# A change to a kernel

A Trainium2 kernel in Tile for eight cores. Each change is traced through the code before it is run; then its result is given, and at the end why.

## The reference

~~~python
import numpy as np
import jax
import jax.numpy as jnp
def _softmax(x, axis=-1):
    return jax.nn.softmax(x, axis=axis)
def _gelu(x):
    return jax.nn.gelu(x, approximate=True)
def _silu(x):
    return jax.nn.silu(x)
def _sigmoid(x):
    return jax.nn.sigmoid(x)
def _layernorm(x, axis=-1, eps=1e-5):
    m = jnp.mean(x, axis=axis, keepdims=True)
    v = jnp.var(x, axis=axis, keepdims=True)
    return (x - m) / jnp.sqrt(v + eps)
def _scatter_add(tgt, idx, src, axis=0):
    return tgt.at[idx].add(src)
def _segment_sum(src, seg, n):
    return jax.ops.segment_sum(src, seg, n)
kernel_name = 'mk_conv_seq_d1_conv_nchw1024_6e6e71'
def setup_float32(seed: int = 0):
    np.random.seed(seed)
    _w = jnp.asarray
    def _rec_inputs():
        import jax
        import jax.numpy as jnp
        _gk = jax.random.key(0)
        x = -0.000125 + 0.9999 * jax.random.normal(jax.random.fold_in(_gk, 1), (32, 1024, 32, 32), jnp.float32)
        return x
    x = _rec_inputs()
    def _L0_conv_setup():
        import jax, jax.numpy as jnp
        import numpy as np
        HPLANES = 256
        def _maxpool2(x):
            B, C, H, W = x.shape
            return x.reshape(B, C, H // 2, 2, W // 2, 2).max(axis=(3, 5))
        key = jax.random.key(0)
        ks = jax.random.split(key, 5)
        B, C, H, W = (32, 1024, 32, 32)
        hp = HPLANES
        std = 0.01
        return {'x': jax.random.normal(ks[0], (B, C, H, W), jnp.float32), 'theta_w': jax.random.normal(ks[1], (hp, C), jnp.float32) * std, 'theta_b': jnp.zeros((hp,), jnp.float32), 'phi_w': jax.random.normal(ks[2], (hp, C), jnp.float32) * std, 'phi_b': jnp.zeros((hp,), jnp.float32), 'g_w': jax.random.normal(ks[3], (hp, C), jnp.float32) * std, 'g_b': jnp.zeros((hp,), jnp.float32), 'z_w': jax.random.normal(ks[4], (C, hp), jnp.float32) * std, 'z_b': jnp.zeros((C,), jnp.float32)}
    _L0_conv_all = _L0_conv_setup()
    _L0_conv_in = {k: v for k, v in _L0_conv_all.items() if k in ('theta_w', 'theta_b', 'phi_w', 'phi_b', 'g_w', 'g_b', 'z_w', 'z_b', )}
    del _L0_conv_all
    return {
        "x": x,
        "L0_conv_theta_w": _L0_conv_in["theta_w"],
        "L0_conv_theta_b": _L0_conv_in["theta_b"],
        "L0_conv_phi_w": _L0_conv_in["phi_w"],
        "L0_conv_phi_b": _L0_conv_in["phi_b"],
        "L0_conv_g_w": _L0_conv_in["g_w"],
        "L0_conv_g_b": _L0_conv_in["g_b"],
        "L0_conv_z_w": _L0_conv_in["z_w"],
        "L0_conv_z_b": _L0_conv_in["z_b"],
    }
def reference_float32(x, L0_conv_theta_w, L0_conv_theta_b, L0_conv_phi_w, L0_conv_phi_b, L0_conv_g_w, L0_conv_g_b, L0_conv_z_w, L0_conv_z_b):
    import jax
    import jax.numpy as jnp
    def _L0_conv_ref(x, theta_w, theta_b, phi_w, phi_b, g_w, g_b, z_w, z_b):
        import jax, jax.numpy as jnp
        import numpy as np
        HPLANES = 256
        def _maxpool2(x):
            B, C, H, W = x.shape
            return x.reshape(B, C, H // 2, 2, W // 2, 2).max(axis=(3, 5))
        B, C, H, W = x.shape
        hp = theta_w.shape[0]
        q = jnp.einsum('bchw,dc->bdhw', x, theta_w) + theta_b[None, :, None, None]
        q = q.reshape(B, hp, H * W)
        xpool = _maxpool2(x)
        k = jnp.einsum('bchw,dc->bdhw', xpool, phi_w) + phi_b[None, :, None, None]
        k = k.reshape(B, hp, -1)
        v = jnp.einsum('bchw,dc->bdhw', xpool, g_w) + g_b[None, :, None, None]
        v = v.reshape(B, hp, -1)
        qk = jnp.einsum('bdn,bdm->bnm', q, k) * hp ** (-0.5)
        p = jax.nn.softmax(qk, axis=-1)
        vp = jnp.einsum('bdm,bnm->bdn', v, p)
        vp = vp.reshape(B, hp, H, W)
        out = jnp.einsum('bdhw,cd->bchw', vp, z_w) + z_b[None, :, None, None]
        return out + x
    def _gn(v, G=32, eps=1e-5):
        B_, C_, H_, W_ = v.shape
        g = v.reshape(B_, G, C_ // G, H_, W_)
        m = jnp.mean(g, axis=(2, 3, 4), keepdims=True)
        s = jnp.var(g, axis=(2, 3, 4), keepdims=True)
        return ((g - m) / jnp.sqrt(s + eps)).reshape(v.shape)
    def _ln_c(v, eps=1e-6):
        m = jnp.mean(v, axis=1, keepdims=True)
        s = jnp.var(v, axis=1, keepdims=True)
        return (v - m) / jnp.sqrt(s + eps)
    def _ln_t(v, eps=1e-5):
        m = jnp.mean(v, axis=-1, keepdims=True)
        s = jnp.var(v, axis=-1, keepdims=True)
        return (v - m) / jnp.sqrt(s + eps)
    def _to_tokens(v):
        B_, C_, H_, W_ = v.shape
        return v.reshape(B_, C_, H_ * W_).transpose(0, 2, 1)
    def _from_tokens(t, like):
        B_, C_, H_, W_ = like.shape
        return t.transpose(0, 2, 1).reshape(B_, C_, H_, W_)
    x = _L0_conv_ref(x, L0_conv_theta_w, L0_conv_theta_b, L0_conv_phi_w, L0_conv_phi_b, L0_conv_g_w, L0_conv_g_b, L0_conv_z_w, L0_conv_z_b)
    return x
_drawn_inputs = setup_float32
def setup_float32(seed=0):
    import zlib
    import numpy as np
    out = dict(_drawn_inputs(seed))
    spreads = {'L0_conv_theta_b': (0.0, 0.8),
     'L0_conv_phi_b': (0.0, 0.8),
     'L0_conv_g_b': (0.0, 0.467),
     'L0_conv_z_b': (0.0, 0.1)}
    factors = {'L0_conv_theta_w': 8.0, 'L0_conv_phi_w': 8.0}
    for name, (base, spread) in spreads.items():
        noise = np.random.default_rng([zlib.crc32(name.encode()), seed]).standard_normal(out[name].shape)
        drawn = base * np.exp(spread * noise) if base else spread * noise
        out[name] = jnp.asarray(drawn.astype(out[name].dtype))
    for name, factor in factors.items():
        out[name] = (out[name] * factor).astype(out[name].dtype)
    return out
def setup_inputs():
    return {k: jnp.asarray(v).astype(jnp.bfloat16) for k, v in setup_float32(0).items()}
def reference(**inputs):
    out = reference_float32(**{k: v.astype(jnp.float32) for k, v in inputs.items()})
    return jax.tree.map(lambda v: v.astype(jnp.bfloat16), out)
~~~

## The kernel

This version passes the check below.

~~~python
from concourse import mybir, bass
from concourse.libnrt import PhysicalAddress, logical_to_physical_core_id
from concourse.kernels.custom_comms.operand import get_peer_info
from concourse.masks import make_identity
ET = mybir.EngineType
AF = mybir.ActivationFunctionType
ALU = mybir.AluOpType
AX = mybir.AxisListType
BF = mybir.dt.bfloat16
F32 = mybir.dt.float32
NSLOT = 5
NL = 4
P = 128
NJ = 8
def input_shard_spec():
    return {}
def nslots(r):
    return 2 if r == 0 else (5 if r <= 2 else 4)
def batch_of(r, s):
    if s == 4:
        return 29 + r
    return (4 * r + 28) % 32 + s
def out_order():
    order = []
    for s in range(NSLOT):
        for j in range(NJ):
            for r in range(8):
                if s < nslots(r):
                    order.append((r, s, j))
    own = [(0, 0, j) for j in range(3)]
    return own + [o for o in order if o not in own]
def kernel(tc, ins, outs):
    nc = tc.nc
    out = outs[0]
    x = ins["x"]
    W = {k: ins["L0_conv_%s_w" % k] for k in ("theta", "phi", "g", "z")}
    B = {k: ins["L0_conv_%s_b" % k] for k in ("theta", "phi", "g", "z")}
    pid = nc.partition_id()
    with (
        tc.sbuf_pool(name="const", bufs=1) as cp,
        tc.sbuf_pool(name="xs", bufs=5) as xp_pool,
        tc.sbuf_pool(name="land", bufs=1) as lp,
        tc.sbuf_pool(name="work", bufs=2) as wk,
        tc.psum_pool(name="ps", bufs=2) as ps,
    ):
        land = {(r, l): lp.tile([P, 1024], BF, name="land_%d_%d" % (r, l)) for r in range(1, 8) for l in range(NL)}
        ident = cp.tile([P, P], BF, name="ident")
        make_identity(nc, ident[:])
        warm = cp.tile([P, 512], BF, name="warm")
        nc.vector.memset(warm[:], 0.0)
        stage = xp_pool.tile([P, 4, 2, 1024], BF, tag="xt", name="stage")
        for i, k in enumerate(("theta", "phi", "g")):
            nc.sync.dma_start(out=stage[:, i], in_=W[k].rearrange("(t p) c -> p t c", p=P))
        bias16 = cp.tile([P, 16], BF, name="bias16")
        nc.vector.memset(bias16[:, 6:8], 0.0)
        with nc.allow_non_contiguous_dma(reason="bias vectors, a value per partition"):
            for i, k in enumerate(("theta", "phi", "g")):
                nc.scalar.dma_start(out=bias16[:, 2 * i : 2 * i + 2], in_=B[k].rearrange("(t p) -> p t", p=P))
            nc.scalar.dma_start(out=bias16[:, 8:16], in_=B["z"].rearrange("(t p) -> p t", p=P))
        xt = []
        base = (pid * 4 + 28) % 32
        for s in range(NSLOT):
            t = xp_pool.tile([P, 8, 1024], BF, tag="xt", name="xt%d" % s)
            xt.append(t)
            if s >= 2:
                nc.vector.memset(t[:].rearrange("p c n -> p (c n)").bitcast(mybir.dt.uint32), 0)
            bidx = base + s if s < 4 else 29 + pid
            if s == 4:
                cond = (pid >= 1) & (pid <= 2)
                bidx = 30 + (pid == 2)
            elif s >= 2:
                cond = pid != 0
            else:
                cond = None
            src = x[bass.ds(bidx, 1)].rearrange("b (k p) h w -> p (b k) (h w)", p=P)
            step = 2
            for c in range(0, 8, step):
                kw = {} if cond is None else dict(cond=cond)
                nc.sync.dma_start(out=t[:, c : c + step, :], in_=src[:, c : c + step, :], **kw)
            if s == 0:
                nc.sync.dma_start(out=stage[:, 3].rearrange("p t (u d) -> p (t u) d", d=256), in_=W["z"].rearrange("(t p) d -> p t d", p=P))
        bias = cp.tile([P, 16], F32, name="bias")
        nc.vector.tensor_copy(bias[:], bias16[:])
        tb = cp.tile([P, 2], F32, name="tb")
        nc.vector.tensor_scalar(tb[:], bias[:, 0:2], 1.0 / 16.0, None, op0=ALU.mult)
        pb, gb, zb = bias[:, 2:4], bias[:, 4:6], bias[:, 8:16]
        for i in range(8):
            wp = ps.tile([P, 512], F32, tag="s", name="wp")
            nc.tensor.matmul(wp[:], warm[:, 0:128], warm[:], start=True, stop=True)
        wT = {}
        for i, k in enumerate(("theta", "phi", "g")):
            wT[k] = cp.tile([P, 8, 256], BF, name="wT_" + k)
            for h in range(2):
                tp = ps.tile([P, 4, 256], BF, tag="pt", name="tp")
                for c in range(4):
                    for t in range(2):
                        nc.tensor.transpose(tp[:, c, t * P : (t + 1) * P], stage[:, i, t, (4 * h + c) * P : (4 * h + c + 1) * P], ident[:])
                if h == 0:
                    nc.vector.tensor_copy(wT[k][:, 4 * h : 4 * h + 4], tp[:])
                else:
                    nc.scalar.copy(wT[k][:, 4 * h : 4 * h + 4], tp[:])
        zT = cp.tile([P, 2, 1024], BF, name="zT")
        def transpose_z():
            zn = stage[:, 3].rearrange("p t (u d) -> p (t u) d", d=256)
            for t in range(2):
                tp = ps.tile([P, 8, P], BF, tag="pt", name="tp")
                for u in range(8):
                    nc.tensor.transpose(tp[:, u], zn[:, u, t * P : (t + 1) * P], ident[:])
                if t == 0:
                    nc.vector.tensor_copy(zT[:, t].rearrange("p (u c) -> p u c", u=8), tp[:])
                else:
                    nc.scalar.copy(zT[:, t].rearrange("p (u c) -> p u c", u=8), tp[:])
        for s in range(NSLOT):
            t = xt[s]
            row = wk.tile([P, 8, 512], BF, tag="row", name="row", bufs=1)
            xq = wk.tile([P, 8, 256], BF, tag="xq", name="xq")
            q = wk.tile([P, 2, 1024], BF, tag="q", name="q")
            kk = wk.tile([P, 2, 256], BF, tag="kk", name="kk")
            vT = wk.tile([P, 2, 256], BF, tag="vT", name="vT")
            for c in range(0, 8, 2):
                xv = t[:, c : c + 2].rearrange("p c (h a w) -> p (c h) a w", a=2, w=32)
                rv = row[:, c : c + 2].rearrange("p c (h w) -> p (c h) w", w=32)
                nc.vector.tensor_tensor(rv, xv[:, :, 0], xv[:, :, 1], op=ALU.max)
                pv = row[:, c : c + 2].rearrange("p c (n a) -> p (c n) a", a=2)
                nc.vector.tensor_tensor(xq[:, c : c + 2].rearrange("p c n -> p (c n)"), pv[:, :, 0], pv[:, :, 1], op=ALU.max)
            kp = ps.tile([P, 2, 256], F32, tag="s", name="kp")
            vp_ = ps.tile([P, 2, 256], F32, tag="s", name="vps")
            def q_part(nh, chunks, qps):
                for c in chunks:
                    for d in range(2):
                        nc.tensor.matmul(qps[d][:], wT["theta"][:, c, d * P : (d + 1) * P], t[:, c, nh * 512 : (nh + 1) * 512], start=(c == 0), stop=(c == 7))
            def q_out(nh, qps):
                for d in range(2):
                    nc.scalar.activation(q[:, d, nh * 512 : (nh + 1) * 512], qps[d][:], AF.Identity, bias=tb[:, d : d + 1], scale=1.0 / 16.0)
            qps = [ps.tile([P, 512], F32, tag="mm", name="qps", bufs=4) for _ in range(2)]
            for c in range(8):
                q_part(0, [c], qps)
                for d in range(2):
                    nc.tensor.matmul(kp[:, d], wT["phi"][:, c, d * P : (d + 1) * P], xq[:, c], start=(c == 0), stop=(c == 7), skip_group_check=True)
                for m in range(2):
                    nc.tensor.matmul(vp_[:, m], xq[:, c, m * P : (m + 1) * P], wT["g"][:, c], start=(c == 0), stop=(c == 7), skip_group_check=True)
            for d in range(2):
                nc.scalar.activation(kk[:, d], kp[:, d], AF.Identity, bias=pb[:, d : d + 1], scale=1.0)
            q_out(0, qps)
            nc.vector.tensor_copy(vT[:], vp_[:])
            pT = wk.tile([P, 2, 1024], BF, tag="pT", name="pT")
            vv = wk.tile([P, 2, 1024], BF, tag="vv", name="vv")
            for nh in range(2):
                if nh == 1:
                    qps = [ps.tile([P, 512], F32, tag="mm", name="qps", bufs=4) for _ in range(2)]
                    q_part(1, range(8), qps)
                    q_out(1, qps)
                    if s == 0:
                        pass
                ptp = [ps.tile([P, 512], F32, tag="pt", name="ptp") for _ in range(2)]
                for pr in range(2):
                    sp = ps.tile([P, 2, 256], F32, tag="s", name="sp")
                    pe = wk.tile([P, 2, 256], BF, tag="pe", name="pe", bufs=3)
                    st = wk.tile([P, 8], F32, tag="st", name="st", bufs=4)
                    for i in range(2):
                        n0 = nh * 512 + (pr * 2 + i) * P
                        for d in range(2):
                            nc.tensor.matmul(sp[:, i], q[:, d, n0 : n0 + P], kk[:, d], start=(d == 0), stop=(d == 1), skip_group_check=True)
                    nc.vector.tensor_reduce(st[:, 0:2], sp[:], axis=AX.X, op=ALU.max, negate=True)
                    for i in range(2):
                        nc.scalar.activation(pe[:, i], sp[:, i], AF.Exp, bias=st[:, i : i + 1], scale=1.0, accum_out=st[:, 2 + i : 3 + i])
                    nc.vector.reciprocal(st[:, 4:6], st[:, 2:4])
                    for i in range(2):
                        dg = wk.tile([P, P], BF, tag="dg", name="dg", bufs=4)
                        nc.vector.tensor_scalar(dg[:], ident[:], st[:, 4 + i : 5 + i], None, op0=ALU.mult)
                        nn = (pr * 2 + i) * P
                        for m in range(2):
                            nc.tensor.matmul(ptp[m][:, nn : nn + P], pe[:, i, m * P : (m + 1) * P], dg[:], start=True, stop=True, skip_group_check=True)
                if s == 0 and nh == 0:
                    pass
                nc.vector.tensor_copy(pT[:, 0, nh * 512 : (nh + 1) * 512], ptp[0][:])
                nc.scalar.copy(pT[:, 1, nh * 512 : (nh + 1) * 512], ptp[1][:])
                for d in range(2):
                    vps = ps.tile([P, 512], F32, tag="mm", name="vps2", bufs=4)
                    for m in range(2):
                        nc.tensor.matmul(vps[:], vT[:, m, d * P : (d + 1) * P], pT[:, m, nh * 512 : (nh + 1) * 512], start=(m == 0), stop=(m == 1))
                    nc.scalar.activation(vv[:, d, nh * 512 : (nh + 1) * 512], vps[:], AF.Identity, bias=gb[:, d : d + 1], scale=1.0)
                if s == 0 and nh == 0:
                    transpose_z()
                if s == 0:
                    z_stage(nc, ps, zT, vv, t, zb, [(ct, nh) for ct in range(8)])
            if s != 0:
                z_stage(nc, ps, zT, vv, t, zb, [(ct, nh) for ct in range(8) for nh in range(2)])
        def chunk_parts(s, j):
            if s == 0:
                nh, c = j // 4, (j % 4) * 2
                return [xt[0][:, c + u, nh * 512 : (nh + 1) * 512] for u in range(2)]
            return [xt[s][:, j]]
        def out_view(b, s, j):
            o = out[b].rearrange("(k p) h w -> p k (h w)", p=P)
            if s == 0:
                nh, c = j // 4, (j % 4) * 2
                return o[:, c : c + 2, nh * 512 : (nh + 1) * 512]
            return o[:, j]
        def own_view(s, j):
            if s == 0:
                nh, c = j // 4, (j % 4) * 2
                return xt[0][:, c : c + 2, nh * 512 : (nh + 1) * 512]
            return xt[s][:, j]
        def peer(arm, rank):
            lg = arm.logical - arm.logical % 8 + rank
            return PhysicalAddress.from_phys(logical_to_physical_core_id(lg, arm.node_id_4), node_id=arm.node_id_4)
        lands = [land[r, l][:] for r in range(1, 8) for l in range(NL)]
        with tc.collective(replica_groups=[list(range(8))], shared_outs=lands, sems=8 * NL) as cc:
            recv = {(r, l): cc.sems[(r - 1) * NL + l] for r in range(1, 8) for l in range(NL)}
            credit = cc.sems[7 * NL :]
            for arm in tc.SwitchCoreId([ET.Pool, ET.SP], n=128):
                me = arm.logical % 8
                if me == 0:
                    cc.wait_entry_barrier(synchronizes=lands)
                    for r, s, j in out_order():
                        b = batch_of(r, s)
                        if r == 0:
                            nc.sync.dma_start(out=out_view(b, s, j), in_=own_view(s, j))
                            continue
                        g = s * NJ + j
                        l = g % NL
                        pa = peer(arm, r)
                        n = len(chunk_parts(s, j)) * bin(get_peer_info(pa, arm.pa).peer_dma_mask).count("1")
                        cc.wait_inc(recv[r, l], n, acquire=[land[r, l][:]])
                        lv = land[r, l][:]
                        if s == 0:
                            lv = lv.rearrange("p (u n) -> p u n", u=2)
                        nc.sync.dma_start(out=out_view(b, s, j), in_=lv)
                        if g + NL < nslots(r) * NJ:
                            pi = get_peer_info(arm.pa, pa)
                            one = pi.peer_dma_mask & -pi.peer_dma_mask
                            cc.remote_sem_update(credit[l], pid=pi.peer_pid, routing_id=pi.peer_routing_id, dma_engine_mask=one, release=[land[r, l][:]])
                else:
                    pi = get_peer_info(arm.pa, peer(arm, 0))
                    for g in range(nslots(me) * NJ):
                        s, j = g // NJ, g % NJ
                        l = g % NL
                        if g >= NL:
                            cc.wait_inc(credit[l], 1, block_collective=True)
                        parts = chunk_parts(s, j)
                        w = 1024 // len(parts)
                        for u, part in enumerate(parts):
                            cc.remote_dma(land[me, l][:, u * w : (u + 1) * w], part, remote_sem=recv[me, l], pid=pi.peer_pid, routing_id=pi.peer_routing_id, dma_engine_mask=pi.peer_dma_mask)
def z_stage(nc, ps, zT, vv, t, zb, pieces):
    for ct, nh in pieces:
        op = ps.tile([P, 512], F32, tag="mm", name="op", bufs=4)
        ns = slice(nh * 512, (nh + 1) * 512)
        for d in range(2):
            nc.tensor.matmul(op[:], zT[:, d, ct * P : (ct + 1) * P], vv[:, d, ns], start=(d == 0), stop=(d == 1))
        nc.vector.scalar_tensor_tensor(t[:, ct, ns], op[:], zb[:, ct : ct + 1], t[:, ct, ns], op0=ALU.add, op1=ALU.add)
~~~

## The check

Each version is built for the chip and then run in the instruction-level simulator with its race detector on. The run must end, and the outputs must be finite and agree with the reference within bounds. A version can fail by a data race, a semaphore race, a deadlock, NaN or inf, wrong values, a read of memory that it has not written, or a refusal by the build. The simulator fills memory that was never written with NaN and refuses most reads of bytes that still belong to an earlier tile. Tile gives a tile its slot at its first write; tiles of one tag take their slots in the order in which the code first writes them, while other ready work may be reordered; a deadlock over slots is found when the kernel is built.

## Change 1, to the kernel above

~~~diff
--- before.py
+++ after.py
@@ -12,6 +12,7 @@
 NL = 4
 P = 128
 NJ = 8
+OWN_FIRST = 3
 def input_shard_spec():
     return {}
 def nslots(r):
@@ -21,14 +22,18 @@
         return 29 + r
     return (4 * r + 28) % 32 + s
 def out_order():
-    order = []
-    for s in range(NSLOT):
-        for j in range(NJ):
-            for r in range(8):
-                if s < nslots(r):
-                    order.append((r, s, j))
-    own = [(0, 0, j) for j in range(3)]
-    return own + [o for o in order if o not in own]
+    first = [(0, 0, j) for j in range(OWN_FIRST)]
+    for j in range(NJ):
+        for r in range(8):
+            if (r, 0, j) not in first:
+                first.append((r, 0, j))
+    rest = []
+    for r in range(8):
+        n = (nslots(r) - 1) * NJ
+        for i in range(n):
+            pos = (i + 0.5) / n if r else 0.2 + 0.7 * (i + 0.5) / n
+            rest.append((pos, r, 1 + i // NJ, i % NJ))
+    return first + [(r, s, j) for _, r, s, j in sorted(rest)]
 def kernel(tc, ins, outs):
     nc = tc.nc
     out = outs[0]
@@ -38,199 +43,274 @@
     pid = nc.partition_id()
     with (
         tc.sbuf_pool(name="const", bufs=1) as cp,
-        tc.sbuf_pool(name="xs", bufs=5) as xp_pool,
+        tc.sbuf_pool(name="xs", bufs=1) as xp_pool,
         tc.sbuf_pool(name="land", bufs=1) as lp,
         tc.sbuf_pool(name="work", bufs=2) as wk,
         tc.psum_pool(name="ps", bufs=2) as ps,
     ):
         land = {(r, l): lp.tile([P, 1024], BF, name="land_%d_%d" % (r, l)) for r in range(1, 8) for l in range(NL)}
+        lands = [land[r, l][:] for r in range(1, 8) for l in range(NL)]
         ident = cp.tile([P, P], BF, name="ident")
         make_identity(nc, ident[:])
-        warm = cp.tile([P, 512], BF, name="warm")
-        nc.vector.memset(warm[:], 0.0)
-        stage = xp_pool.tile([P, 4, 2, 1024], BF, tag="xt", name="stage")
-        for i, k in enumerate(("theta", "phi", "g")):
-            nc.sync.dma_start(out=stage[:, i], in_=W[k].rearrange("(t p) c -> p t c", p=P))
-        bias16 = cp.tile([P, 16], BF, name="bias16")
-        nc.vector.memset(bias16[:, 6:8], 0.0)
-        with nc.allow_non_contiguous_dma(reason="bias vectors, a value per partition"):
-            for i, k in enumerate(("theta", "phi", "g")):
-                nc.scalar.dma_start(out=bias16[:, 2 * i : 2 * i + 2], in_=B[k].rearrange("(t p) -> p t", p=P))
-            nc.scalar.dma_start(out=bias16[:, 8:16], in_=B["z"].rearrange("(t p) -> p t", p=P))
-        xt = []
-        base = (pid * 4 + 28) % 32
-        for s in range(NSLOT):
-            t = xp_pool.tile([P, 8, 1024], BF, tag="xt", name="xt%d" % s)
-            xt.append(t)
-            if s >= 2:
-                nc.vector.memset(t[:].rearrange("p c n -> p (c n)").bitcast(mybir.dt.uint32), 0)
-            bidx = base + s if s < 4 else 29 + pid
-            if s == 4:
-                cond = (pid >= 1) & (pid <= 2)
-                bidx = 30 + (pid == 2)
-            elif s >= 2:
-                cond = pid != 0
+        xt = [xp_pool.tile([P, 8, 1024], BF, name="xt%d" % s) for s in range(NSLOT)]
+        for s in (2, 3):
+            nc.gpsimd.memset(xt[s][:].rearrange("p c n -> p (c n)").bitcast(mybir.dt.uint32), 0)
+        engines = {ET.PE, ET.Activation, ET.DVE, ET.SP}
+        with tc.manual_schedule(engines=engines):
+            compute(tc, nc, ins, W, B, x, pid, cp, wk, ps, xt, ident)
+        exchange(tc, nc, out, xt, land, lands)
+def compute(tc, nc, ins, W, B, x, pid, cp, wk, ps, xt, ident):
+    warm = cp.tile([P, 512], BF, name="warm")
+    nc.vector.memset(warm[:], 0.0)
+    stage = xt[4][:].rearrange("p c n -> p (c n)").rearrange("p (k t c) -> p k t c", k=4, t=2)
+    for i, k in enumerate(("theta", "phi", "g")):
+        nc.sync.dma_start(out=stage[:, i], in_=W[k].rearrange("(t p) c -> p t c", p=P))
+    brow = cp.tile([16, P], BF, name="brow")
+    nc.vector.memset(brow[:], 0.0)
+    for (i, n), k in zip(((0, 2), (2, 2), (4, 2), (8, 8)), ("theta", "phi", "g", "z")):
+        nc.scalar.dma_start(out=brow[i : i + n, :], in_=B[k].rearrange("(t p) -> t p", p=P))
+    base = (pid * 4 + 28) % 32
+    for s in range(NSLOT):
+        kw = {}
+        bidx = base + s
+        if s == 4:
+            kw = dict(cond=(pid >= 1) & (pid <= 2))
+            bidx = 30 + (pid == 2)
+        elif s >= 2:
+            kw = dict(cond=pid != 0)
+        src = x[bass.ds(bidx, 1)].rearrange("b (k p) h w -> p (b k) (h w)", p=P)
+        for c, n in ((0, 2), (2, 2), (4, 2), (6, 1), (7, 1)) if s == 0 else ((0, 2), (2, 2), (4, 2), (6, 2)):
+            nc.sync.dma_start(out=xt[s][:, c : c + n, :], in_=src[:, c : c + n, :], **kw)
+        if s == 0:
+            nc.sync.dma_start(out=stage[:, 3].rearrange("p t (u d) -> p (t u) d", d=256), in_=W["z"].rearrange("(t p) d -> p t d", p=P))
+    def bank(tag, shape, dt=F32, name="b"):
+        return ps.tile(shape, dt, tag=tag, name=name + "_" + tag, bufs={"mm": 3, "s": 2, "pt": 2, "kv": 1}[tag])
+    def warm_up(n):
+        for _ in range(n):
+            wp = bank("mm", [P, 512], name="wp")
+            nc.tensor.matmul(wp[:], warm[:, 0:P], warm[:], start=True, stop=True)
+    wT = {k: cp.tile([P, 8, 256], BF, name="wT_" + k) for k in ("theta", "phi", "g")}
+    zT = cp.tile([P, 2, 1024], BF, name="zT")
+    def transpose_w(i, k, on):
+        for h in range(2):
+            tp = bank("pt" if h else "s", [P, 4, 256], BF, name="tp")
+            for c in range(4):
+                for t in range(2):
+                    nc.tensor.transpose(tp[:, c, t * P : (t + 1) * P], stage[:, i, t, (4 * h + c) * P : (4 * h + c + 1) * P], ident[:])
+            if on[h] == "v":
+                nc.vector.tensor_copy(wT[k][:, 4 * h : 4 * h + 4], tp[:])
             else:
-                cond = None
-            src = x[bass.ds(bidx, 1)].rearrange("b (k p) h w -> p (b k) (h w)", p=P)
-            step = 2
-            for c in range(0, 8, step):
-                kw = {} if cond is None else dict(cond=cond)
-                nc.sync.dma_start(out=t[:, c : c + step, :], in_=src[:, c : c + step, :], **kw)
-            if s == 0:
-                nc.sync.dma_start(out=stage[:, 3].rearrange("p t (u d) -> p (t u) d", d=256), in_=W["z"].rearrange("(t p) d -> p t d", p=P))
-        bias = cp.tile([P, 16], F32, name="bias")
-        nc.vector.tensor_copy(bias[:], bias16[:])
-        tb = cp.tile([P, 2], F32, name="tb")
-        nc.vector.tensor_scalar(tb[:], bias[:, 0:2], 1.0 / 16.0, None, op0=ALU.mult)
-        pb, gb, zb = bias[:, 2:4], bias[:, 4:6], bias[:, 8:16]
-        for i in range(8):
-            wp = ps.tile([P, 512], F32, tag="s", name="wp")
-            nc.tensor.matmul(wp[:], warm[:, 0:128], warm[:], start=True, stop=True)
-        wT = {}
-        for i, k in enumerate(("theta", "phi", "g")):
-            wT[k] = cp.tile([P, 8, 256], BF, name="wT_" + k)
-            for h in range(2):
-                tp = ps.tile([P, 4, 256], BF, tag="pt", name="tp")
-                for c in range(4):
-                    for t in range(2):
-                        nc.tensor.transpose(tp[:, c, t * P : (t + 1) * P], stage[:, i, t, (4 * h + c) * P : (4 * h + c + 1) * P], ident[:])
-                if h == 0:
-                    nc.vector.tensor_copy(wT[k][:, 4 * h : 4 * h + 4], tp[:])
+                nc.scalar.copy(wT[k][:, 4 * h : 4 * h + 4], tp[:])
+    def transpose_z(t):
+        zn = stage[:, 3].rearrange("p t (u d) -> p (t u) d", d=256)
+        tp = bank("mm", [P, 8, P], BF, name="tp")
+        for u in range(8):
+            nc.tensor.transpose(tp[:, u], zn[:, u, t * P : (t + 1) * P], ident[:])
+        (nc.vector.tensor_copy if t == 0 else nc.scalar.copy)(zT[:, t].rearrange("p (u c) -> p u c", u=8), tp[:])
+    warm_up(9)
+    transpose_w(0, "theta", "va")
+    warm_up(2)
+    transpose_w(1, "phi", "va")
+    bias = cp.tile([P, 16], F32, name="bias")
+    tb = cp.tile([P, 2], F32, name="tb")
+    gb16 = cp.tile([P, 2], BF, name="gb16")
+    bp = bank("kv", [P, 16], BF, name="bp")
+    nc.tensor.transpose(bp[:], brow[:], ident[0:16, 0:16])
+    nc.vector.tensor_copy(bias[:], bp[:])
+    nc.vector.tensor_scalar(tb[:], bias[:, 0:2], 1.0 / 16.0, None, op0=ALU.mult)
+    nc.vector.tensor_copy(gb16[:], bias[:, 4:6])
+    warm_up(2)
+    transpose_w(2, "g", "aa")
+    warm_up(3)
+    pb, zbg = bias[:, 2:4], cp.tile([P, 8], F32, name="zbg")
+    def fold_gb():
+        zp = bank("kv", [P, 8], name="zp")
+        for ct in range(8):
+            for d in range(2):
+                nc.tensor.matmul(zp[:, ct : ct + 1], zT[:, d, ct * P : (ct + 1) * P], gb16[:, d : d + 1], start=(ct == 0 and d == 0), stop=(d == 1), skip_group_check=True)
+        nc.vector.tensor_tensor(zbg[:], zp[:], bias[:, 8:16], op=ALU.add)
+    class Slot:
+        def __init__(self, s):
+            self.s, self.t = s, xt[s]
+            self.row = wk.tile([P, 8, 512], BF, tag="row", name="row", bufs=1)
+            self.xq = wk.tile([P, 8, 256], BF, tag="xq", name="xq")
+            self.q = wk.tile([P, 2, 1024], BF, tag="q", name="q")
+            self.kk = wk.tile([P, 2, 256], BF, tag="kk", name="kk")
+            self.vT = wk.tile([P, 2, 256], BF, tag="vT", name="vT")
+            self.qps = {}
+        def pool(self, c, n):
+            xv = self.t[:, c : c + n].rearrange("p c (h a w) -> p (c h) a w", a=2, w=32)
+            rv = self.row[:, c : c + n].rearrange("p c (h w) -> p (c h) w", w=32)
+            nc.vector.tensor_tensor(rv, xv[:, :, 0], xv[:, :, 1], op=ALU.max)
+            pv = self.row[:, c : c + n].rearrange("p c (n a) -> p (c n) a", a=2)
+            nc.vector.tensor_tensor(self.xq[:, c : c + n].rearrange("p c n -> p (c n)"), pv[:, :, 0], pv[:, :, 1], op=ALU.max)
+        def q_mm(self, nh, d, cs):
+            if (nh, d) not in self.qps:
+                self.qps[nh, d] = bank("mm", [P, 512], name="q")
+            for c in cs:
+                nc.tensor.matmul(self.qps[nh, d][:], wT["theta"][:, c, d * P : (d + 1) * P], self.t[:, c, nh * 512 : (nh + 1) * 512], start=(c == 0), stop=(c == 7))
+        def q_out(self, nh, d, on="a"):
+            o, i = self.q[:, d, nh * 512 : (nh + 1) * 512], self.qps[nh, d][:]
+            if on == "a":
+                nc.scalar.activation(o, i, AF.Identity, bias=tb[:, d : d + 1], scale=1.0 / 16.0)
+            else:
+                nc.vector.tensor_scalar(o, i, 1.0 / 16.0, tb[:, d : d + 1], op0=ALU.mult, op1=ALU.add)
+        def q_step(self, nh, d):
+            self.q_mm(nh, d, range(8))
+            self.q_out(nh, d)
+        def k_mm(self, cs):
+            if cs[0] == 0:
+                self.kp = bank("kv", [P, 2, 256], name="k")
+            for c in cs:
+                for d in range(2):
+                    nc.tensor.matmul(self.kp[:, d], wT["phi"][:, c, d * P : (d + 1) * P], self.xq[:, c], start=(c == 0 and d == 0), stop=(c == 7), skip_group_check=True)
+        def k_out(self, on="aa"):
+            for d in range(2):
+                if on[d] == "a":
+                    nc.scalar.activation(self.kk[:, d], self.kp[:, d], AF.Identity, bias=pb[:, d : d + 1], scale=1.0)
                 else:
-                    nc.scalar.copy(wT[k][:, 4 * h : 4 * h + 4], tp[:])
-        zT = cp.tile([P, 2, 1024], BF, name="zT")
-        def transpose_z():
-            zn = stage[:, 3].rearrange("p t (u d) -> p (t u) d", d=256)
-            for t in range(2):
-                tp = ps.tile([P, 8, P], BF, tag="pt", name="tp")
-                for u in range(8):
-                    nc.tensor.transpose(tp[:, u], zn[:, u, t * P : (t + 1) * P], ident[:])
-                if t == 0:
-                    nc.vector.tensor_copy(zT[:, t].rearrange("p (u c) -> p u c", u=8), tp[:])
-                else:
-                    nc.scalar.copy(zT[:, t].rearrange("p (u c) -> p u c", u=8), tp[:])
-        for s in range(NSLOT):
-            t = xt[s]
-            row = wk.tile([P, 8, 512], BF, tag="row", name="row", bufs=1)
-            xq = wk.tile([P, 8, 256], BF, tag="xq", name="xq")
-            q = wk.tile([P, 2, 1024], BF, tag="q", name="q")
-            kk = wk.tile([P, 2, 256], BF, tag="kk", name="kk")
-            vT = wk.tile([P, 2, 256], BF, tag="vT", name="vT")
-            for c in range(0, 8, 2):
-                xv = t[:, c : c + 2].rearrange("p c (h a w) -> p (c h) a w", a=2, w=32)
-                rv = row[:, c : c + 2].rearrange("p c (h w) -> p (c h) w", w=32)
-                nc.vector.tensor_tensor(rv, xv[:, :, 0], xv[:, :, 1], op=ALU.max)
-                pv = row[:, c : c + 2].rearrange("p c (n a) -> p (c n) a", a=2)
-                nc.vector.tensor_tensor(xq[:, c : c + 2].rearrange("p c n -> p (c n)"), pv[:, :, 0], pv[:, :, 1], op=ALU.max)
-            kp = ps.tile([P, 2, 256], F32, tag="s", name="kp")
-            vp_ = ps.tile([P, 2, 256], F32, tag="s", name="vps")
-            def q_part(nh, chunks, qps):
-                for c in chunks:
-                    for d in range(2):
-                        nc.tensor.matmul(qps[d][:], wT["theta"][:, c, d * P : (d + 1) * P], t[:, c, nh * 512 : (nh + 1) * 512], start=(c == 0), stop=(c == 7))
-            def q_out(nh, qps):
+                    nc.vector.tensor_scalar(self.kk[:, d], self.kp[:, d], pb[:, d : d + 1], None, op0=ALU.add)
+        def k_step(self):
+            self.k_mm(range(8))
+            self.k_out()
+        def v_step(self):
+            vp = bank("kv", [P, 2, 256], name="v")
+            for c in range(8):
+                for m in range(2):
+                    nc.tensor.matmul(vp[:, m], self.xq[:, c, m * P : (m + 1) * P], wT["g"][:, c], start=(c == 0 and m == 0), stop=(c == 7), skip_group_check=True)
+            nc.scalar.copy(self.vT[:], vp[:])
+        def scores(self, u):
+            sp = bank("s", [P, 2, 256], name="sp")
+            pe = wk.tile([P, 2, 256], BF, tag="pe", name="pe", bufs=3)
+            st = wk.tile([P, 8], F32, tag="st", name="st", bufs=4)
+            for i in range(2):
+                n0 = (u * 2 + i) * P
                 for d in range(2):
-                    nc.scalar.activation(q[:, d, nh * 512 : (nh + 1) * 512], qps[d][:], AF.Identity, bias=tb[:, d : d + 1], scale=1.0 / 16.0)
-            qps = [ps.tile([P, 512], F32, tag="mm", name="qps", bufs=4) for _ in range(2)]
-            for c in range(8):
-                q_part(0, [c], qps)
-                for d in range(2):
-                    nc.tensor.matmul(kp[:, d], wT["phi"][:, c, d * P : (d + 1) * P], xq[:, c], start=(c == 0), stop=(c == 7), skip_group_check=True)
+                    nc.tensor.matmul(sp[:, i], self.q[:, d, n0 : n0 + P], self.kk[:, d], start=(d == 0), stop=(d == 1), skip_group_check=True)
+            nc.vector.tensor_reduce(st[:, 0:2], sp[:], axis=AX.X, op=ALU.max, negate=True)
+            for i in range(2):
+                nc.scalar.activation(pe[:, i], sp[:, i], AF.Exp, bias=st[:, i : i + 1], scale=1.0, accum_out=st[:, 2 + i : 3 + i])
+            return pe, st
+        def norm(self, st):
+            nc.vector.reciprocal(st[:, 4:6], st[:, 2:4])
+            dg = [wk.tile([P, P], BF, tag="dg", name="dg", bufs=4) for _ in range(2)]
+            for i in range(2):
+                nc.vector.tensor_scalar(dg[i][:], ident[:], st[:, 4 + i : 5 + i], None, op0=ALU.mult)
+            return dg
+        def p_T(self, u, pe, dg, pT, on):
+            tp = bank("pt", [P, 2, 256], name="tp")
+            for i in range(2):
                 for m in range(2):
-                    nc.tensor.matmul(vp_[:, m], xq[:, c, m * P : (m + 1) * P], wT["g"][:, c], start=(c == 0), stop=(c == 7), skip_group_check=True)
+                    nc.tensor.matmul(tp[:, m, i * P : (i + 1) * P], pe[:, i, m * P : (m + 1) * P], dg[i][:], start=True, stop=True, skip_group_check=True)
+            o = pT[:, :, (u % 2) * 256 : (u % 2) * 256 + 256]
+            (nc.vector.tensor_copy if on == "v" else nc.scalar.copy)(o, tp[:])
+        def vp(self, pT, on):
+            vv = wk.tile([P, 2, 512], BF, tag="vv", name="vv", bufs=2)
             for d in range(2):
-                nc.scalar.activation(kk[:, d], kp[:, d], AF.Identity, bias=pb[:, d : d + 1], scale=1.0)
-            q_out(0, qps)
-            nc.vector.tensor_copy(vT[:], vp_[:])
-            pT = wk.tile([P, 2, 1024], BF, tag="pT", name="pT")
-            vv = wk.tile([P, 2, 1024], BF, tag="vv", name="vv")
-            for nh in range(2):
-                if nh == 1:
-                    qps = [ps.tile([P, 512], F32, tag="mm", name="qps", bufs=4) for _ in range(2)]
-                    q_part(1, range(8), qps)
-                    q_out(1, qps)
-                    if s == 0:
-                        pass
-                ptp = [ps.tile([P, 512], F32, tag="pt", name="ptp") for _ in range(2)]
-                for pr in range(2):
-                    sp = ps.tile([P, 2, 256], F32, tag="s", name="sp")
-                    pe = wk.tile([P, 2, 256], BF, tag="pe", name="pe", bufs=3)
-                    st = wk.tile([P, 8], F32, tag="st", name="st", bufs=4)
-                    for i in range(2):
-                        n0 = nh * 512 + (pr * 2 + i) * P
-                        for d in range(2):
-                            nc.tensor.matmul(sp[:, i], q[:, d, n0 : n0 + P], kk[:, d], start=(d == 0), stop=(d == 1), skip_group_check=True)
-                    nc.vector.tensor_reduce(st[:, 0:2], sp[:], axis=AX.X, op=ALU.max, negate=True)
-                    for i in range(2):
-                        nc.scalar.activation(pe[:, i], sp[:, i], AF.Exp, bias=st[:, i : i + 1], scale=1.0, accum_out=st[:, 2 + i : 3 + i])
-                    nc.vector.reciprocal(st[:, 4:6], st[:, 2:4])
-                    for i in range(2):
-                        dg = wk.tile([P, P], BF, tag="dg", name="dg", bufs=4)
-                        nc.vector.tensor_scalar(dg[:], ident[:], st[:, 4 + i : 5 + i], None, op0=ALU.mult)
-                        nn = (pr * 2 + i) * P
-                        for m in range(2):
-                            nc.tensor.matmul(ptp[m][:, nn : nn + P], pe[:, i, m * P : (m + 1) * P], dg[:], start=True, stop=True, skip_group_check=True)
-                if s == 0 and nh == 0:
-                    pass
-                nc.vector.tensor_copy(pT[:, 0, nh * 512 : (nh + 1) * 512], ptp[0][:])
-                nc.scalar.copy(pT[:, 1, nh * 512 : (nh + 1) * 512], ptp[1][:])
-                for d in range(2):
-                    vps = ps.tile([P, 512], F32, tag="mm", name="vps2", bufs=4)
-                    for m in range(2):
-                        nc.tensor.matmul(vps[:], vT[:, m, d * P : (d + 1) * P], pT[:, m, nh * 512 : (nh + 1) * 512], start=(m == 0), stop=(m == 1))
-                    nc.scalar.activation(vv[:, d, nh * 512 : (nh + 1) * 512], vps[:], AF.Identity, bias=gb[:, d : d + 1], scale=1.0)
-                if s == 0 and nh == 0:
-                    transpose_z()
-                if s == 0:
-                    z_stage(nc, ps, zT, vv, t, zb, [(ct, nh) for ct in range(8)])
-            if s != 0:
-                z_stage(nc, ps, zT, vv, t, zb, [(ct, nh) for ct in range(8) for nh in range(2)])
-        def chunk_parts(s, j):
-            if s == 0:
-                nh, c = j // 4, (j % 4) * 2
-                return [xt[0][:, c + u, nh * 512 : (nh + 1) * 512] for u in range(2)]
-            return [xt[s][:, j]]
-        def out_view(b, s, j):
-            o = out[b].rearrange("(k p) h w -> p k (h w)", p=P)
-            if s == 0:
-                nh, c = j // 4, (j % 4) * 2
-                return o[:, c : c + 2, nh * 512 : (nh + 1) * 512]
-            return o[:, j]
-        def own_view(s, j):
-            if s == 0:
-                nh, c = j // 4, (j % 4) * 2
-                return xt[0][:, c : c + 2, nh * 512 : (nh + 1) * 512]
-            return xt[s][:, j]
-        def peer(arm, rank):
-            lg = arm.logical - arm.logical % 8 + rank
-            return PhysicalAddress.from_phys(logical_to_physical_core_id(lg, arm.node_id_4), node_id=arm.node_id_4)
-        lands = [land[r, l][:] for r in range(1, 8) for l in range(NL)]
-        with tc.collective(replica_groups=[list(range(8))], shared_outs=lands, sems=8 * NL) as cc:
-            recv = {(r, l): cc.sems[(r - 1) * NL + l] for r in range(1, 8) for l in range(NL)}
-            credit = cc.sems[7 * NL :]
-            for arm in tc.SwitchCoreId([ET.Pool, ET.SP], n=128):
-                me = arm.logical % 8
+                vps = bank("pt", [P, 512], name="vp")
+                for m in range(2):
+                    nc.tensor.matmul(vps[:], self.vT[:, m, d * P : (d + 1) * P], pT[:, m], start=(m == 0), stop=(m == 1))
+                (nc.vector.tensor_copy if on[d] == "v" else nc.scalar.copy)(vv[:, d], vps[:])
+            return vv
+        def z(self, nh, ct, vv, on):
+            op = bank("mm", [P, 512], name="op")
+            o = self.t[:, ct, nh * 512 : (nh + 1) * 512]
+            for d in range(2):
+                nc.tensor.matmul(op[:], zT[:, d, ct * P : (ct + 1) * P], vv[:, d], start=(d == 0), stop=(d == 1 and on == "v"))
+            if on == "v":
+                nc.vector.scalar_tensor_tensor(o, op[:], zbg[:, ct : ct + 1], o, op0=ALU.add, op1=ALU.add)
+            else:
+                nc.tensor.matmul(op[:], ident[:], o, start=False, stop=True)
+                nc.scalar.activation(o, op[:], AF.Identity, bias=zbg[:, ct : ct + 1], scale=1.0)
+        def back(self, nh, gap, zgap, zon):
+            pT = wk.tile([P, 2, 512], BF, tag="pT", name="pT", bufs=2)
+            a = [self.scores(2 * nh + i) for i in range(2)]
+            gap()
+            for i in range(2):
+                dg = self.norm(a[i][1])
+                self.p_T(i, a[i][0], dg, pT, "av"[i])
+            gap()
+            vv = self.vp(pT, "av")
+            gap()
+            for ct in range(8):
+                self.z(nh, ct, vv, zon[ct])
+                zgap()
+    def popper(steps):
+        def f():
+            if steps:
+                steps.pop(0)()
+        return f
+    cur = Slot(0)
+    for c, n in ((0, 2), (2, 2), (4, 2), (6, 1), (7, 1)):
+        cur.pool(c, n)
+        for d in range(2):
+            cur.q_mm(0, d, range(c, c + n))
+        cur.k_mm(range(c, c + n))
+    cur.q_out(0, 0, "a")
+    cur.q_out(0, 1, "v")
+    cur.k_out("av")
+    def zt():
+        transpose_z(0)
+        transpose_z(1)
+        fold_gb()
+    cur.back(0, popper([cur.v_step, zt]), lambda: None, "vavavava")
+    for d in range(2):
+        cur.q_step(1, d)
+    for s in range(NSLOT):
+        nxt = Slot(s + 1) if s + 1 < NSLOT else None
+        qs, pools, kv = [], [], []
+        if nxt:
+            qs = [lambda nh=nh, d=d: nxt.q_step(nh, d) for nh in range(2) for d in range(2)]
+            pools = [lambda c=c: nxt.pool(c, 2) for c in range(0, 8, 2)]
+            kv = [nxt.k_step, nxt.v_step]
+        if s > 0:
+            cur.back(0, popper(qs), popper(pools), "vavavava")
+            rest = qs + kv
+            cur.back(1, popper(rest), lambda: None, "vvavvavv")
+        else:
+            rest = qs
+            cur.back(1, popper(rest), popper(pools), "vavavava")
+            rest += kv
+        for f in rest:
+            f()
+        cur = nxt
+def exchange(tc, nc, out, xt, land, lands):
+    def place(s, j):
+        if s == 0:
+            c = (j % 4) * 2
+            return slice(c, c + 2), slice((j // 4) * 512, (j // 4 + 1) * 512)
+        return slice(j, j + 1), slice(0, 1024)
+    def parts(s, j):
+        cs, ns = place(s, j)
+        return [xt[s][:, c, ns] for c in range(cs.start, cs.stop)]
+    def peer(arm, rank):
+        lg = arm.logical - arm.logical % 8 + rank
+        return PhysicalAddress.from_phys(logical_to_physical_core_id(lg, arm.node_id_4), node_id=arm.node_id_4)
+    with tc.collective(replica_groups=[list(range(8))], shared_outs=lands, sems=8 * NL) as cc:
+        recv = {(r, l): cc.sems[(r - 1) * NL + l] for r in range(1, 8) for l in range(NL)}
+        credit = cc.sems[7 * NL :]
+        for arm in tc.SwitchCoreId([ET.Pool, ET.SP], n=128):
+            me = arm.logical % 8
+            with tc.manual_schedule(engines={ET.SP, ET.Pool}):
                 if me == 0:
                     cc.wait_entry_barrier(synchronizes=lands)
                     for r, s, j in out_order():
-                        b = batch_of(r, s)
+                        cs, ns = place(s, j)
+                        ov = out[batch_of(r, s)].rearrange("(k p) h w -> p k (h w)", p=P)[:, cs, ns]
                         if r == 0:
-                            nc.sync.dma_start(out=out_view(b, s, j), in_=own_view(s, j))
+                            nc.sync.dma_start(out=ov, in_=xt[s][:, cs, ns])
                             continue
                         g = s * NJ + j
                         l = g % NL
+                        buf = land[r, l][:]
                         pa = peer(arm, r)
-                        n = len(chunk_parts(s, j)) * bin(get_peer_info(pa, arm.pa).peer_dma_mask).count("1")
-                        cc.wait_inc(recv[r, l], n, acquire=[land[r, l][:]])
-                        lv = land[r, l][:]
-                        if s == 0:
-                            lv = lv.rearrange("p (u n) -> p u n", u=2)
-                        nc.sync.dma_start(out=out_view(b, s, j), in_=lv)
+                        n = len(parts(s, j)) * bin(get_peer_info(pa, arm.pa).peer_dma_mask).count("1")
+                        cc.wait_inc(recv[r, l], n, acquire=[buf])
+                        nc.sync.dma_start(out=ov, in_=buf.rearrange("p (u n) -> p u n", u=len(parts(s, j))))
                         if g + NL < nslots(r) * NJ:
                             pi = get_peer_info(arm.pa, pa)
                             one = pi.peer_dma_mask & -pi.peer_dma_mask
-                            cc.remote_sem_update(credit[l], pid=pi.peer_pid, routing_id=pi.peer_routing_id, dma_engine_mask=one, release=[land[r, l][:]])
+                            cc.remote_sem_update(credit[l], pid=pi.peer_pid, routing_id=pi.peer_routing_id, dma_engine_mask=one, release=[buf])
                 else:
                     pi = get_peer_info(arm.pa, peer(arm, 0))
                     for g in range(nslots(me) * NJ):
@@ -238,14 +318,7 @@
                         l = g % NL
                         if g >= NL:
                             cc.wait_inc(credit[l], 1, block_collective=True)
-                        parts = chunk_parts(s, j)
-                        w = 1024 // len(parts)
-                        for u, part in enumerate(parts):
+                        ps_ = parts(s, j)
+                        w = 1024 // len(ps_)
+                        for u, part in enumerate(ps_):
                             cc.remote_dma(land[me, l][:, u * w : (u + 1) * w], part, remote_sem=recv[me, l], pid=pi.peer_pid, routing_id=pi.peer_routing_id, dma_engine_mask=pi.peer_dma_mask)
-def z_stage(nc, ps, zT, vv, t, zb, pieces):
-    for ct, nh in pieces:
-        op = ps.tile([P, 512], F32, tag="mm", name="op", bufs=4)
-        ns = slice(nh * 512, (nh + 1) * 512)
-        for d in range(2):
-            nc.tensor.matmul(op[:], zT[:, d, ct * P : (ct + 1) * P], vv[:, d, ns], start=(d == 0), stop=(d == 1))
-        nc.vector.scalar_tensor_tensor(t[:, ct, ns], op[:], zb[:, ct : ct + 1], t[:, ct, ns], op0=ALU.add, op1=ALU.add)
~~~

### Trace

1. The diff, hunk by hunk.
 - `OWN_FIRST`, `out_order`: rank 0's output order; slot 0 first, the rest sorted by `pos`.
 - Pools: `xs` goes to `bufs=1`, with five tiles `xt0`..`xt4`, each under its own name. `xt[2]` and `xt[3]` are zeroed on gpsimd. `compute` runs inside `tc.manual_schedule`.
 - `stage` is no longer a tile but a view of `xt[4]`. Biases load into `brow` [16, 128] and are transposed through the PE.
 - Input loads: one loop over `NSLOT`, conditional for slots 2..4.
 - PSUM tags: mm 3, s 2, pt 2, kv 1.
 - `kp`, `vp` and `zp` use `start` only on the first matmul of the bank. `fold_gb` builds `zbg`. The z stage gains an identity matmul and ACT evacuation.
 - `Slot` methods and poppers interleave slot s with slot s+1.
 - `exchange`: the same protocol, with `place`/`parts`, inside a manual schedule on SP and Pool.

2. `out_order`. For each rank the sequence must rise in g = 8s+j, as the senders issue it. Slot 0 is emitted with j rising. In `rest`, for r=1, n = 4*8 = 32, and pos = (i+0.5)/32 rises with i, giving s = 1 + i//8 from 1 to 4. For r=3, n = 24, s from 1 to 3. For r=0, n = 8, s=1. Nothing is doubled, because `if (r, 0, j) not in first` skips the three own pieces. The landing index l = g % 4 therefore keeps its meaning.

3. Space. PSUM: 3+2+2+1 = 8 banks, and the largest tiles ([P,4,256] BF, [P,8,P] BF, [P,512] F32) are 2 KiB each, so it exactly fills. SBUF: x tiles stay at 80 KiB and landings at 56 KiB, while `pT` and `vv` shrink from 8 KiB to 4 KiB each; the total does not grow materially.

4. `stage` shares bytes with `xt[4]`. The view is `xt[4][:]`, 8*1024 = 8192 elements, split k=4, t=2, c=1024: all 8192 elements are used. Stage index 0 is chunks 0-1, 1 is chunks 2-3, 2 is chunks 4-5, 3 is chunks 6-7. Before the change, `stage` was a separate tile of tag "xt", with six tiles on five slots. `xt4` then took stage's slot only after stage's last reader, since a slot is handed over on release. That protection left with the separate tile.

5. Question: does the slot-4 load come before or after the transposes that read the weights? Order of writes and reads in the code of `compute`:
 - `nc.sync.dma_start(out=stage[:, i], ...)` for theta, phi, g: writes chunks 0..5 of `xt[4]`.
 - loop s=0: loads `xt[0]`, then z into `stage[:, 3]`: chunks 6..7 of `xt[4]`.
 - loop s=1,2,3: other tiles.
 - loop s=4: `bidx = 30 + (pid == 2)`, `cond=(pid >= 1) & (pid <= 2)`, and `nc.sync.dma_start(out=xt[s][:, c : c + n, :], ...)` for (0,2), (2,2), (4,2), (6,2): all eight chunks.
 - only after this loop: `transpose_w(0, "theta", "va")`, then phi, g, and later `transpose_z` within `zt`, all reading `stage`.

 Dependencies follow the access history in program order. The slot-4 load is a later write to the same bytes as the weight loads, so it waits for them. The transposes are reads after the slot-4 write, so they wait for that load. There is one tile, so no slot hand-over can move the load behind the readers.

6. Consequence per core. For pid 0 and pid 3..7 the condition is false and the weights remain in `xt[4]`; their `wT` and `zT` are right. For pid 1 and 2 the condition is true: chunks 0..7 hold image 30 or 31. `stage[:, 0]` then gives channels p and 128+p of x as rows of "theta". `wT["theta"]`, `wT["phi"]`, `wT["g"]` and `zT` are all built from x with spread near 1 instead of weights with spread 0.08 or 0.01. Could the transposes be meant to precede the load? No second weight load and no earlier transpose appears in the printed code.

7. Are the values finite? With q near 32/16 in size and k in the tens, scores reach perhaps thousands; `tensor_reduce` with `negate=True` supplies -max as the Exp bias, so exponents are at most 0 and the row sum is at least about 1. The reciprocal is finite. v in the tens and z weights near 1 over 256 terms give hundreds, well inside bf16. So ranks 1 and 2 produce finite, wildly wrong results for slots 0..3, and for slot 4. These go through `recv` to `out` as ten of the 32 images.

8. Race for those bytes: every pair in step 5 is on one tile and hence ordered by tracked dependencies; no unordered access arises. In slot 4 on other cores, weights act as input, finite and written, and never sent, since `nslots(me)` limits g. `xt[2]` and `xt[3]` on pid 0 come from the memsets.

9. kv accumulation. In `k_mm`, `start=(c == 0 and d == 0)` clears the bank's bits; d=1 at c=0 finds clear bits and overwrites, then c=1..7 add. This is the first-matmul-only idiom the Trainium skill gives under "PSUM — Partial Sum Buffer". `fold_gb` does likewise: column ct is overwritten at d=0 and added to at d=1.

10. Slot waits on kv (one bank): bias transpose, kp (evacuated by `k_out`), vp by `v_step` in the first gap, zp in the second gap; each is evacuated before the next allocation. mm: slot 0 holds two q banks, released by `q_out` before `zt` and z allocate. Poppers at s=1: three gaps run three `q_step`s, zgap runs four pools, then the second back runs one `q_step`, `k_step`, `v_step`. `pools` are complete before `k_step`. No cycle shows.

11. Bias algebra: softmax rows sum to 1, so dropping g_b from v and adding z·g_b through `zbg` is equivalent; `gb16` restores a bf16 input exactly. The ACT z path adds x by `ident` times `o` before `zbg`: legal operands, PSUM evacuated once.

12. Exchange: n = `len(parts)` times mask bits still matches the sender's DMAs, two for slot 0 and one after. Credits are g >= 4 against `g + NL < nslots(r) * NJ`, equal counts.

13. Weighing: the one fault is step 5, certain on every schedule for cores 1 and 2: weights overwritten by x before they are transposed, ordered and finite. The forecast is that the run ends and the comparison with the reference fails on the images of ranks 1 and 2.

Verdict before the run: it gives wrong values (chance of passing: 4 in 100).

### Result

The version gave wrong values.

~~~text
AssertionError: relative error 3.502952e+02 > 2e-2
assert 350.29521504077564 < 0.02
~~~

## Trying a fix

Step 5 found it: on cores 1 and 2 the slot-4 load overwrites `stage`, a view of `xt[4]`, before the weight transposes read it. The message's 350.295, against the bound 0.02, measures the outputs built from those false weights. The load must follow `transpose_z(1)` in the code.

~~~diff
--- before.py
+++ after.py
@@ -71,5 +71,5 @@
         nc.scalar.dma_start(out=brow[i : i + n, :], in_=B[k].rearrange("(t p) -> t p", p=P))
     base = (pid * 4 + 28) % 32
-    for s in range(NSLOT):
+    def load(s):
         kw = {}
         bidx = base + s
@@ -84,4 +84,6 @@
         if s == 0:
             nc.sync.dma_start(out=stage[:, 3].rearrange("p t (u d) -> p (t u) d", d=256), in_=W["z"].rearrange("(t p) d -> p t d", p=P))
+    for s in range(NSLOT - 1):
+        load(s)
     def bank(tag, shape, dt=F32, name="b"):
         return ps.tile(shape, dt, tag=tag, name=name + "_" + tag, bufs={"mm": 3, "s": 2, "pt": 2, "kv": 1}[tag])
@@ -253,4 +255,5 @@
         transpose_z(0)
         transpose_z(1)
+        load(NSLOT - 1)
         fold_gb()
     cur.back(0, popper([cur.v_step, zt]), lambda: None, "vavavava")
~~~

All transposes of `stage` now precede the slot-4 write in the code, so the load waits for them, and the first `pool` of slot 4 comes later still. It is the last SP load of `compute`, so no earlier load waits behind it; tile sizes and counts are unchanged. The remaining risks are a fault in the exchange or the bias folding that the wrong values hid, and the conditional load placed inside the compute schedule. Neither looks likely. Chance of passing: 87 in 100.

The patched version passed the check.

The pass confirms that moving the slot-4 load behind both halves of `transpose_z` is enough, and that the bias folding and the exchange hid no fault that this check finds; the patched version was not run on a chip. The patch cures the fault. By the order of the code, a place straight after `cur.back(0, ...)` would do as well, since `zt` has run by then; that version was not run.

## Why change 1 failed

Tile orders conflicting accesses to one tile as the code writes them; it does not know which contents a reader was meant to get. A read placed after two writes of the same bytes therefore gets the second, with no race to report.

In the original kernel `stage` was its own tile of tag "xt", and `xt4` could take that slot only after the last read of `stage`.

A chip executes the same ordered overwrite, so it would be harmed too.

The trace in hindsight. Step 5 decided it, and it holds: the slot-4 load precedes every transpose in code order, on one tile. Step 4 had already named the lost slot hand-over, and step 6 the cores affected.

The failing run bears out step 7: the values were finite and wrong. The patched version keeps the kv accumulation, the bias folding and the exchange that steps 9, 11 and 12 closed, so these did not fail the check.

To carry over. When a staging tile becomes a view of a buffer that is loaded later, check that the later load stands in the code after the last read of the staged data, including under conditions that hold on only some cores.
